# A change to a kernel

A Trainium2 kernel in raw Bass. Each change is traced through the code before it is run; then its result is given, and at the end why.

## The inputs

From the reference program:

~~~python
kernel_name = 'mk_adaln_d1_jaxref_r8_c516b9'
~~~

The reference program's inputs, by name, type and shape:

~~~text
L0_attn_x: float32 [2, 512, 256]
L0_attn_in_proj_w: float32 [1288, 256]
L0_attn_conv_w: float32 [768, 1, 4]
L0_attn_conv_b: float32 [768]
L0_attn_A_log: float32 [8]
L0_attn_D: float32 [8]
L0_attn_dt_bias: float32 [8]
L0_attn_norm_w: float32 [512]
L0_attn_out_proj_w: float32 [256, 512]
L0_ffn_Wg: float32 [256, 8]
L0_ffn_W1: float32 [8, 256, 352]
L0_ffn_W3: float32 [8, 256, 352]
L0_ffn_W2: float32 [8, 352, 256]
L0_ffn_sw1: float32 [256, 352]
L0_ffn_sw3: float32 [256, 352]
L0_ffn_sw2: float32 [352, 256]
L0_c: float32 [2, 256]
L0_wmod: float32 [256, 1536]
~~~

## The kernel

This version passes the check below. Parts that the changes do not touch are left out, as marked.

~~~python
from contextlib import ExitStack
import concourse.bass as bass
from concourse import mybir
P = 128
D = 256
KD = D // P
NB = 2
L = 512
NT = NB * L // P
TB = L // P
DI = 512
MD = DI // P
NH = 8
HD = DI // NH
NS = 128
Q = 64
NQ = P // Q
TAPS = 4
MC = MD + 2
DPROJ = 2 * DI + 2 * NS + NH
NE = 8
EB = 4
CAP = NB * L // NE
HID = 352
JH = 3
HJ = [0, P, HID - P]
DUP = HJ[1] + P - HJ[2]
EPS = 1e-5
C_CW = 0
C_CB = C_CW + MC * TAPS
C_NW = C_CB + MC
C_D = C_NW + MD
C_AL = C_D + MD
C_DB = C_AL + NH
C_C = C_DB + NH
C_WG = C_C + KD * NB
NPACK = C_WG + KD * NE
SA, CA, GA, SB, CB, GB = range(6)
def build(nc, x, in_w, out_w, pack, wmod, w1, w3, w2, sw1, sw3, sw2, out):
    f32, bf16, i32 = mybir.dt.float32, mybir.dt.bfloat16, mybir.dt.int32
    ALU, ACT, AX = mybir.AluOpType, mybir.ActivationFunctionType, mybir.AxisListType
    mod_rows = nc.dram_tensor("mod_rows", (NB, 4, D), f32, kind="Internal").ap()
    xd = nc.dram_tensor("xd", (NE * CAP + NB * L, D), f32, kind="Internal").ap()
    oe = nc.dram_tensor("oe", (NE * CAP, D), f32, kind="Internal").ap()
    with ExitStack() as ctx:
        def sb(name, shape, dt=f32):
            return ctx.enter_context(nc.sbuf_tensor(name, shape, dt))
        def sem(name):
            return ctx.enter_context(nc.semaphore(name))
        ident = sb("ident", [P, P])
# ... lines 51 to 92 left out
        xcT = sb("xcT", [P, MC, NB * L])
        zs = sb("zs", [P, MD, NB * L])
        NDT = NT * NH
# ... lines 96 to 102 left out
        expa = sb("expa", [P, NH])
        a = sb("a", [P, NT, NH])
        dec = sb("dec", [P, NB, 2 + NQ, TB, NH])
        wm_flat = wm[:, :, :].rearrange("p k n -> p (k n)")
        win_flat = win[:, :, :].rearrange("p k n -> p (k n)")
        al = sb("al", [P, 2, NH, Q])
        btok = sb("btok", [P, 2, NS])
        gm = sb("gm", [P, 2, Q])
        lm = wm_flat[:, 0:2 * NH * Q].rearrange("p (r h l) -> p r h l", r=2, h=NH)
        xdt = wm_flat[:, 2 * DI:4 * DI].rearrange("p (r n) -> p r n", r=2)
        stdec = wm_flat[:, 4 * DI:6 * DI].rearrange("p (q n) -> p q n", q=NQ)
        xdd = win_flat[:, 0:2 * DI].rearrange("p (r n) -> p r n", r=2)
        y = win_flat[:, 2 * DI:4 * DI].rearrange("p (r n) -> p r n", r=2)
        yoff = win_flat[:, 4 * DI:5 * DI]
        st = sb("st", [P, 2, NQ, DI])
# ... lines 118 to 151 left out
        gath = xcT[:, 0:2, :].rearrange("p m (t d) -> p (m t) d", d=D)
        res = xcT[:, 2:4, :].rearrange("p m (t d) -> p (m t) d", d=D)
        bank = [ctx.enter_context(nc.psum_tensor(f"bank{i}", [P, 512], f32))[:, :] for i in range(8)]
        SEG, XY, BG, YD, YOFF, MISC = 0, 2, 3, 4, 5, 7
        ST = [1, 6]
        proj_bank = [2, 3, 4, 5]
        mc_ps = bank[6][:, 0:2 * NB * KD]
        dt_ps = bank[7][:, 0:NDT]
        out_ps = bank[MISC][:, 0:D]
        small_ps = bank[ST[0]][:, 0:(2 + NQ) * TB * NH]
        ssq_ps = bank[MISC][:, 352:352 + NT]
        lg_ps = bank[MISC][:, 360:360 + NT * NE]
        pos_ps = bank[YD][:, 0:NT * NE]
        b_ps = bank[BG][:, 0:P]
        g_ps = bank[BG][:, P:P + Q]
        h2T_ps = bank[BG][:, 2 * P:4 * P]
        up_bank = [(0, 1), (5, 6)]
        down_bank = [3, 4]
        xdT_bank = [XY, MISC]
        sd_bank = [0, 1, 5, 6]
        s_pack, s_x = sem("pack_in"), [sem("x0_in"), sem("x1_in")]
        s_wma, s_wmb = sem("wmod_a_in"), sem("wmod_b_in")
# ... lines 174 to 181 left out
        s_al, s_xdd, s_sdec, s_yg = sem("a_masked"), sem("x_decayed"), sem("state_decayed"), sem("y_gated")
        s_rr, s_rstd2, s_shg, s_pad = sem("rrms"), sem("rstd2"), sem("shared_gated"), sem("w2_pads")
        s_sc, s_hT, s_tap, s_xc, s_zs = sem("silu_c"), sem("hT"), sem("first_tap"), sem("conv_silu"), sem("z_silu")
        s_mraw, s_dec, s_l, s_btok = sem("mod_rows_raw"), sem("decays"), sem("decay_matrix"), sem("b_tokens")
        s_sq, s_h2T = sem("y_squared"), sem("h2T")
# ... lines 187 to 189 left out
        s_nabs, s_dt, s_wog = sem("neg_abs"), sem("time_steps"), sem("wo_gated")
        s_m, s_xdt, s_gm = sem("m_matrix"), sem("x_dt"), sem("g_masked")
        s_yoffe, s_y, s_st = sem("yoff_scaled"), sem("y_sum"), sem("states")
        s_sqs, s_cent = sem("squares_summed"), sem("x_centred")
        s_ydx, s_rv, s_x1, s_ve2, s_h2 = sem("y_plus_dx"), sem("mean_square"), sem("x1"), sem("variance2"), sem("h2_rows")
        s_sh, s_oh, s_dest, s_gate = sem("logits_shifted"), sem("one_hot"), sem("slots"), sem("gates")
        s_act, s_oes, s_fin = sem("up_act"), sem("expert_rows"), sem("final_rows")
        p_mc, p_mt, p_hT, p_dt, p_proj = sem("p_mod_cols"), sem("p_mod_rows"), sem("p_hT"), sem("p_dt"), sem("p_proj")
        p_small, p_xtok, p_bg, p_seg = sem("p_small"), sem("p_x_tokens"), sem("p_b_g"), sem("p_seg")
        p_yd, p_yoff, p_st, p_yT, p_ssq, p_out = sem("p_y_diag"), sem("p_y_off"), sem("p_state"), sem("p_yT"), sem("p_sum_squares"), sem("p_out")
        p_h2T, p_lg, p_pos = sem("p_h2T"), sem("p_logits"), sem("p_positions")
        p_up, p_xdT, p_dn, p_sd = sem("p_up"), sem("p_slots_T"), sem("p_down"), sem("p_shared_down")
        block = ctx.enter_context(nc.Block())
        def tok(c):
            return slice(c * P, (c + 1) * P)
        def seq(b):
            return slice(b * L, (b + 1) * L)
        def decays_before(c, q):
            return NQ * c + q + 1 - (c // TB + 1)
        PROJ = [0, 1, MC, 2, 3, MC + 1, 4, 5, MC + 2, MC + 3]
        NPROJ = MC + MD
        def place(b, q):
            return b * NPROJ + PROJ.index(q)
        UPS = [("shared", b, j) for b in range(NB) for j in range(JH)] + [("expert", e, 0) for e in range(NE)]
        NSH = NB * JH
# ... lines 215 to 240 left out
            def load_expert(e):
                q = e % EB
                if e >= EB:
                    sp.wait_ge(p_dn, e - EB + 1)
                sp.dma_start(ew1[:, q, :, :], w1[e].rearrange("(k p) n -> p k n", p=P)).then_inc(s_ew[e], 16)
                sp.dma_start(ew3[:, q, :, :], w3[e].rearrange("(k p) n -> p k n", p=P)).then_inc(s_ew[e], 16)
                sp.dma_start(ew2[:, q, 0:2, :], w2[e, 0:2 * P, :].rearrange("(j p) n -> p j n", p=P)).then_inc(s_ew[e], 16)
                sp.dma_start(ew2[DUP:P, q, 2, :], w2[e, 2 * P:HID, :]).then_inc(s_ew[e], 16)
# ... lines 249 to 266 left out
        def _(pool):
            chained = [0]
            def then_wait(ins):
                chained[0] += 1
                ins.then_inc(s_pc, 1)
                pool.wait_ge(s_pc, chained[0])
# ... lines 273 to 326 left out
            pool.memset(ew2[0:DUP, :, 2, :], 0.0).then_inc(s_pad, 1)
            def masked_a(c):
                if c >= 2:
                    pool.wait_ge(p_seg, c - 1)
                pool.tensor_tensor(al[:, c % 2, :, :], le[:, :].unsqueeze(1).to_broadcast([P, NH, Q]),
                                   a[:, c, :].unsqueeze(2).to_broadcast([P, NH, Q]), ALU.mult).then_inc(s_al, 1)
            def rest_decay(c):
                pool.wait_ge(s_xdt, c + 1)
                pool.wait_ge(s_dec, c // TB + 1)
                if c >= 2:
                    pool.wait_ge(p_st, NQ * (c - 1))
                pool.tensor_tensor(xdd[:, c % 2, :].rearrange("p (h d) -> p h d", h=NH),
                                   xdt[:, c % 2, :].rearrange("p (h d) -> p h d", h=NH),
                                   dec[:, c // TB, 1, c % TB, :].unsqueeze(2).to_broadcast([P, NH, HD]),
                                   ALU.mult).then_inc(s_xdd, 1)
            def decayed_state(c, q):
                if c % TB == 0 and q == 0:
                    return
                pool.wait_ge(s_st, NQ * c + q)
                before = st[:, c % 2, 0, :] if q else st[:, (c - 1) % 2, NQ - 1, :]
                pool.tensor_tensor(stdec[:, q, :].rearrange("p (h d) -> p h d", h=NH),
                                   before.rearrange("p (h d) -> p h d", h=NH),
                                   dec[:, c // TB, 2 + q, c % TB, :].unsqueeze(2).to_broadcast([P, NH, HD]),
                                   ALU.mult).then_inc(s_sdec, 1)
            def gated(c):
                pool.wait_ge(s_ydx, c + 1)
                pool.wait_ge(s_zs, MD * (c // TB + 1))
                if c >= 2:
                    pool.wait_ge(p_out, c - 1)
                pool.tensor_tensor(yg[:, c % 2, :, :], ydx[:, c % 2, :, :], zs[:, :, tok(c)], ALU.mult).then_inc(s_yg, 1)
            pool.wait_ge(s_dt, 1)
            masked_a(0)
            masked_a(1)
            rest_decay(0)
            decayed_state(0, 1)
            def gated_shared_weights(b):
                pool.wait_ge(s_rowin, 16)
                pool.wait_ge(s_sh2, 32)
                pool.wait_ge(s_pad, 1)
                pool.tensor_tensor(shw2g[:, b, :, :], shw2[:, :, :],
                                   mrow[:, b, GB - GA, :].unsqueeze(1).to_broadcast([P, JH, D]),
                                   ALU.mult).then_inc(s_shg, 1)
            def rrms(c):
                pool.wait_ge(s_rv, c + 1)
                pool.tensor_tensor(rr[:, c:c + 1], rv[:, c:c + 1], neg_half[:, 0:1], ALU.pow).then_inc(s_rr, 1)
            def norm2(c):
                pool.wait_ge(s_ve2, c + 1)
                pool.tensor_tensor(rstd2[:, c:c + 1], ve2[:, c:c + 1], neg_half[:, 0:1], ALU.pow).then_inc(s_rstd2, 1)
            def scatter(b):
                pool.wait_ge(s_dest, b + 1)
                pool.wait_ge(s_zeroed, 16 * NE)
                for t in range(b * TB, (b + 1) * TB):
                    pool.indirect_dma_start(out=xd, out_offset=bass.IndirectOffsetOnAxis(ap=dest[:, t:t + 1], axis=0),
                                            in_=h2[:, t, :], in_offset=None).then_inc(s_scat, 16)
            for c in range(NT):
                if c + 1 < NT:
                    rest_decay(c + 1)
                    decayed_state(c + 1, 0)
                if c >= 2:
                    rrms(c - 2)
                if c + 2 < NT:
                    masked_a(c + 2)
                if c >= 2:
                    norm2(c - 2)
                if c >= 1:
                    gated(c - 1)
                if c + 1 < NT:
                    decayed_state(c + 1, 1)
                if 2 <= c < 2 + NB:
                    gated_shared_weights(c - 2)
            gated(NT - 1)
# ... lines 398 to 407 left out
        def _(act):
# ... lines 409 to 411 left out
            def hT_out(b):
                for k in range(KD):
                    act.wait_ge(p_hT, KD * b + k + 1)
                    act.activation(hT[:, k, seq(b)], bank[k], ACT.Identity,
                                   bias=mcol[:, (SA * NB + b) * KD + k:(SA * NB + b) * KD + k + 1],
                                   scale=mcol[:, (CA * NB + b) * KD + k:(CA * NB + b) * KD + k + 1]).then_inc(s_hT, 1)
            def first_tap(b, m):
                n, i = place(b, m), b * MC + m
                act.wait_ge(p_proj, n + 1)
                if i >= 3:
                    act.wait_ge(s_xc, i - 2)
                act.activation(acc[:, i % 3, :], bank[proj_bank[n % 4]], ACT.Identity,
                               bias=pk[:, C_CB + m:C_CB + m + 1],
                               scale=pk[:, C_CW + m * TAPS + TAPS - 1:C_CW + m * TAPS + TAPS]).then_inc(s_tap, 1)
            def conv_silu(i):
                b, m = divmod(i, MC)
                act.wait_ge(s_conv, i + 1)
                act.activation(xcT[:, m, seq(b)], acc[:, i % 3, :], ACT.Silu).then_inc(s_xc, 1)
            def z_silu(b, m):
                n = place(b, MC + m)
                act.wait_ge(p_proj, n + 1)
                act.activation(zs[:, m, seq(b)], bank[proj_bank[n % 4]], ACT.Silu).then_inc(s_zs, 1)
# ... lines 434 to 452 left out
            def decays(b):
                act.wait_ge(p_small, b + 1)
                act.activation(dec[:, b, :, :, :].rearrange("p q t h -> p (q t h)"), small_ps, ACT.Exp).then_inc(s_dec, 1)
            def decay_matrix(c):
                act.wait_ge(p_seg, c + 1)
                if c >= 2:
                    act.wait_ge(p_yd, c - 1)
                act.activation(lm[:, c % 2, :, :].rearrange("p h l -> p (h l)"),
                               bank[SEG], ACT.Exp).then_inc(s_l, 1)
            def b_tokens(c):
                act.wait_ge(p_bg, c + 1)
                if c >= 2:
                    act.wait_ge(p_st, NQ * (c - 1))
                act.activation(btok[:, c % 2, :], b_ps, ACT.Copy).then_inc(s_btok, 1)
            def y_squared(c):
                act.wait_ge(s_yg, c + 1)
                if c >= 2:
                    act.wait_ge(s_sqs, c - 1)
                act.activation(sq[:, c % 2, :, :].rearrange("p m n -> p (m n)"),
                               yg[:, c % 2, :, :].rearrange("p m n -> p (m n)"), ACT.Square).then_inc(s_sq, 1)
            def h2T_out(t):
                act.wait_ge(p_h2T, t + 1)
                act.activation(h2T[:, :, tok(t)], h2T_ps.rearrange("p (k n) -> p k n", k=KD), ACT.Copy).then_inc(s_h2T, 1)
            def up_silu(u):
                kind, e, j = UPS[u]
                act.wait_ge(p_up, u + 1)
                if u >= 2:
                    act.wait_ge(s_act, u - 1)
                n = L if kind == "shared" else JH * P
                act.activation(sg[:, u % 2, 0:n], bank[up_bank[u % 2][0]][:, 0:n], ACT.Silu).then_inc(s_sg, 1)
            def slots_T(e):
                act.wait_ge(p_xdT, e + 1)
                if e >= 2:
                    act.wait_ge(p_up, NSH + e - 1)
                act.activation(xdT[:, e % 2, :, :].rearrange("p k n -> p (k n)"),
                               bank[xdT_bank[e % 2]][:, 0:KD * P], ACT.Copy).then_inc(s_xdT, 1)
            decays(0)
            b_tokens(0)
            decay_matrix(0)
            for c in range(NT):
                if c + 1 < NT:
                    if (c + 1) % TB == 0:
                        decays((c + 1) // TB)
                    b_tokens(c + 1)
                    decay_matrix(c + 1)
                if c >= 3:
                    h2T_out(c - 3)
                if c >= 1:
                    y_squared(c - 1)
            y_squared(NT - 1)
            up_silu(0)
            h2T_out(NT - 3)
# ... lines 505 to 518 left out
        def _(dve):
            vec = nc.vector
            chained = [0]
            def then_wait(ins):
                chained[0] += 1
                ins.then_inc(s_vc, 1)
                dve.wait_ge(s_vc, chained[0])
# ... lines 526 to 539 left out
            def conv(b, m):
                n, i = place(b, m), b * MC + m
                dve.wait_ge(s_tap, i + 1)
                ps = bank[proj_bank[n % 4]]
                for s in range(1, TAPS):
                    w = C_CW + m * TAPS + TAPS - 1 - s
                    ins = vec.scalar_tensor_tensor(acc[:, i % 3, s:L], ps[:, 0:L - s], pk[:, w:w + 1],
                                                   acc[:, i % 3, s:L], ALU.mult, ALU.add)
                    if s < TAPS - 1:
                        then_wait(ins)
                ins.then_inc(s_conv, 1)
# ... lines 551 to 585 left out
            def gated_out_weights(b):
                dve.wait_ge(s_rowin, 16)
                dve.wait_ge(s_wo, 16)
                for m in range(MD):
                    vec.scalar_tensor_tensor(wog[:, b, m, :], wo[:, m, :], pk[:, C_NW + m:C_NW + m + 1],
                                             mrow[:, b, 0, :], ALU.mult, ALU.mult).then_inc(s_wog, 1)
            def x_dt(c):
                dve.wait_ge(p_xtok, c + 1)
                if c >= 2:
                    dve.wait_ge(p_yd, c - 1)
                    dve.wait_ge(s_xdd, c - 1)
                vec.tensor_tensor(xdt[:, c % 2, :].rearrange("p (h d) -> p h d", h=NH),
                                  bank[XY].rearrange("p (h d) -> p h d", h=NH),
                                  dt[:, c, :].unsqueeze(2).to_broadcast([P, NH, HD]), ALU.mult).then_inc(s_xdt, 1)
            def g_masked(c):
                dve.wait_ge(s_btok, c + 1)
                vec.tensor_tensor(gm[:, c % 2, :], g_ps, le[:, :], ALU.mult).then_inc(s_gm, 1)
            def m_matrix(c):
                dve.wait_ge(s_l, c + 1)
                dve.wait_ge(s_gm, c + 1)
                vec.tensor_tensor(lm[:, c % 2, :, :], lm[:, c % 2, :, :],
                                  gm[:, c % 2, :].unsqueeze(1).to_broadcast([P, NH, Q]), ALU.mult).then_inc(s_m, 1)
            def y_off(c):
                dve.wait_ge(p_yoff, c + 1)
                dve.wait_ge(s_dec, c // TB + 1)
                vec.tensor_tensor(yoff.rearrange("p (h d) -> p h d", h=NH),
                                  bank[YOFF].rearrange("p (h d) -> p h d", h=NH),
                                  dec[:, c // TB, 0, c % TB, :].unsqueeze(2).to_broadcast([P, NH, HD]),
                                  ALU.mult).then_inc(s_yoffe, 1)
            def y_sum(c):
                dve.wait_ge(s_yoffe, c + 1)
                dve.wait_ge(p_yd, c + 1)
                if c >= 2:
                    dve.wait_ge(p_yT, c - 1)
                vec.tensor_tensor(y[:, c % 2, :], yoff, bank[YD], ALU.add).then_inc(s_y, 1)
            def state(c, q):
                dve.wait_ge(p_st, NQ * c + q + 1)
                if c >= 2:
                    dve.wait_ge(p_yoff, c - 1)
                if c % TB == 0 and q == 0:
                    vec.tensor_copy(st[:, c % 2, q, :], bank[ST[q]]).then_inc(s_st, 1)
                    return
                dve.wait_ge(s_sdec, decays_before(c, q))
                vec.tensor_tensor(st[:, c % 2, q, :], stdec[:, q, :], bank[ST[q]], ALU.add).then_inc(s_st, 1)
            def y_plus_dx(c):
                dve.wait_ge(p_yT, c + 1)
                if c >= 2:
                    dve.wait_ge(s_yg, c - 1)
                for m in range(MD):
                    ins = vec.scalar_tensor_tensor(ydx[:, c % 2, m, :], xcT[:, m, tok(c)], pk[:, C_D + m:C_D + m + 1],
                                                   bank[XY][:, m * P:(m + 1) * P], ALU.mult, ALU.add)
                ins.then_inc(s_ydx, 1)
            def squares_summed(t):
                dve.wait_ge(s_sq, t + 1)
                if t >= 2:
                    dve.wait_ge(p_ssq, t - 1)
                vec.tensor_reduce(sqs[:, t % 2, :], sq[:, t % 2, :, :].rearrange("p m n -> p n m"),
                                  AX.X, ALU.add).then_inc(s_sqs, 1)
            def mean_square(t):
                dve.wait_ge(p_ssq, t + 1)
                vec.tensor_scalar(rv[:, t:t + 1], ssq_ps[:, t:t + 1], 1.0 / DI, EPS, ALU.mult, ALU.add).then_inc(s_rv, 1)
            def x1_stats(t):
                dve.wait_ge(s_rr, t + 1)
                vec.scalar_tensor_tensor(xs[:, t, :], out_ps, rr[:, t:t + 1], xs[:, t, :],
                                         ALU.mult, ALU.add).then_inc(s_x1, 1)
                dve.wait_ge(s_x1, t + 1)
                then_wait(vec.bn_stats(stats2[:, :], xs[:, t, :]))
                then_wait(vec.bn_aggr(mv2[:, t, :], stats2[:, :]))
                vec.tensor_scalar(ve2[:, t:t + 1], mv2[:, t, 1:2], EPS, None, ALU.add).then_inc(s_ve2, 1)
                vec.scalar_tensor_tensor(cent[:, :], xs[:, t, :], mv2[:, t, 0:1], mrow[:, t // TB, CB - GA, :],
                                         ALU.subtract, ALU.mult).then_inc(s_cent, 1)
            def h2_rows(t):
                dve.wait_ge(s_cent, t + 1)
                dve.wait_ge(s_rstd2, t + 1)
                vec.scalar_tensor_tensor(h2[:, t, :], cent[:, :], rstd2[:, t:t + 1], mrow[:, t // TB, SB - GA, :],
                                         ALU.mult, ALU.add).then_inc(s_h2, 1)
            def route(b):
                ts, n = slice(b * TB, (b + 1) * TB), [P, TB, NE]
                lg = lg_ps.rearrange("p (t e) -> p t e", e=NE)[:, ts, :]
                dve.wait_ge(p_lg, (b + 1) * TB)
                then_wait(vec.tensor_reduce(mx[:, ts], lg, AX.X, ALU.max))
                ins = vec.tensor_tensor(sh[:, ts, :], lg, mx[:, ts].unsqueeze(2).to_broadcast(n), ALU.subtract)
                ins.then_inc(s_sh, 1)
                dve.wait_ge(s_sh, b + 1)
                then_wait(vec.scalar_tensor_tensor(cand[:, ts, :], sh[:, ts, :], 0.0, rank[:, :, :], ALU.is_ge, ALU.mult))
                then_wait(vec.tensor_reduce(best[:, ts], cand[:, ts, :], AX.X, ALU.max))
                then_wait(vec.tensor_tensor(oh[:, ts, :], cand[:, ts, :], best[:, ts].unsqueeze(2).to_broadcast(n), ALU.is_equal))
                for t in range(b * TB, (b + 1) * TB):
                    if t == 0:
                        ins = vec.memset(pre[:, 0, :], 0.0)
                    else:
                        ins = vec.tensor_tensor(pre[:, t, :], pre[:, t - 1, :], oh[:, t - 1, :], ALU.add)
                    if t % TB < TB - 1:
                        then_wait(ins)
                ins.then_inc(s_oh, 1)
                then_wait(vec.tensor_tensor(offs[:, ts, :], oh[:, ts, :], slot0[:, :, :], ALU.mult))
                then_wait(vec.tensor_reduce(off[:, ts], offs[:, ts, :], AX.X, ALU.add))
            def slots(b):
                ts = slice(b * TB, (b + 1) * TB)
                dve.wait_ge(p_pos, b + 1)
                then_wait(vec.tensor_tensor(cnts[:, ts, :], pos_ps.rearrange("p (t e) -> p t e", e=NE)[:, ts, :],
                                            oh[:, ts, :], ALU.mult))
                then_wait(vec.tensor_reduce(cnt[:, ts], cnts[:, ts, :], AX.X, ALU.add))
                vec.tensor_scalar(keep[:, ts], cnt[:, ts], float(CAP), None, ALU.is_le)
                then_wait(vec.tensor_tensor(flat[:, ts], cnt[:, ts], off[:, ts], ALU.add))
                then_wait(vec.tensor_tensor(dlt[:, ts], flat[:, ts], spill[:, ts], ALU.subtract))
                then_wait(vec.tensor_tensor(dlt[:, ts], dlt[:, ts], keep[:, ts], ALU.mult))
                vec.tensor_tensor(src[:, ts], flat[:, ts], keep[:, ts], ALU.mult)
                vec.tensor_tensor(dest[:, ts], dlt[:, ts], spill[:, ts], ALU.add).then_inc(s_dest, 1)
            dve.wait_ge(s_const, 1)
            x_dt(0)
            g_masked(0)
            state(0, 0)
            for c in range(NT):
                m_matrix(c)
                state(c, 1)
                if c + 1 < NT:
                    x_dt(c + 1)
                    g_masked(c + 1)
                if c >= 2:
                    squares_summed(c - 2)
                    mean_square(c - 2)
                y_off(c)
                if c >= 2:
                    x1_stats(c - 2)
                if c == NT - 1:
                    route(0)
                y_sum(c)
                if c < NB:
                    gated_out_weights(c)
                if c >= 1:
                    y_plus_dx(c - 1)
                if c + 1 < NT:
                    state(c + 1, 0)
                if c >= 2:
                    h2_rows(c - 2)
            def up_act(u):
                kind, e, j = UPS[u]
                dve.wait_ge(s_sg, u + 1)
                g, w = bank[up_bank[u % 2][1]], sg[:, u % 2, :]
                if kind == "shared":
                    vec.tensor_tensor(shact[:, j, seq(e)], w, g, ALU.mult).then_inc(s_act, 1)
                else:
                    if e >= 2:
                        dve.wait_ge(p_dn, e - 1)
                    vec.tensor_tensor(eact[:, e % 2, :, :].rearrange("p j n -> p (j n)"), w[:, 0:JH * P],
                                      g[:, 0:JH * P], ALU.mult).then_inc(s_act, 1)
# ... lines 733 to 763 left out
        def _(pe):
            mm = pe.matmul
            pe.wait_ge(s_sc, 1)
            def transposed_x(b):
                pe.wait_ge(s_xn, TB * (b + 1))
                for k in range(KD):
                    if b:
                        pe.wait_ge(s_hT, k + 1)
                    for i in range(TB):
                        ins = pe.transpose(bank[k][:, i * P:(i + 1) * P], xn[:, b * TB + i, k * P:(k + 1) * P], ident[:, :])
                    ins.then_inc(p_hT, 1)
            def wait_read(n):
                b, i = divmod(n, NPROJ)
                if PROJ[i] < MC:
                    pe.wait_ge(s_conv, b * MC + PROJ[i] + 1)
                else:
                    pe.wait_ge(s_zs, b * MD + PROJ[i] - MC + 1)
            def project(b, q):
                n = place(b, q)
                col = DI + q * P if q < MC else (q - MC) * P
                if n >= 4:
                    wait_read(n - 4)
                for k in range(KD):
                    ins = mm(bank[proj_bank[n % 4]], win[:, k, col:col + P], hT[:, k, seq(b)],
                             start=(k == 0), stop=(k == KD - 1))
                ins.then_inc(p_proj, 1)
# ... lines 790 to 820 left out
            def small(b):
                if b == 0:
                    pe.wait_ge(s_dt, 1)
                    pe.wait_ge(s_mraw, 2)
                else:
                    pe.wait_ge(s_st, NQ * (TB - 1) + 1)
                n = TB * NH
                rhs = a[:, b * TB:(b + 1) * TB, :].rearrange("p t h -> p (t h)")
                for q, lhs in enumerate((le2[:, :], gt2[:, :], half[:, 0, :], half[:, 1, :])):
                    ins = mm(small_ps[:, q * n:(q + 1) * n], lhs, rhs, start=True, stop=True)
                ins.then_inc(p_small, 1)
            def prep(c):
                b = c // TB
                pe.wait_ge(s_xc, MC * (b + 1))
                if c == 0:
                    for n in range(NB * NPROJ - 4, NB * NPROJ - 2):
                        wait_read(n)
                if c >= 1:
                    pe.wait_ge(s_xdt, c)
                if c >= 3:
                    pe.wait_ge(s_ydx, c - 2)
                for m in range(MD):
                    ins = pe.transpose(bank[XY][:, m * P:(m + 1) * P], xcT[:, m, tok(c)], ident[:, :])
                ins.then_inc(p_xtok, 1)
                if c >= 1:
                    pe.wait_ge(s_gm, c)
                if c >= 5:
                    pe.wait_ge(s_h2T, c - 4)
                pe.transpose(b_ps, xcT[:, MD, tok(c)], ident[:, :])
                for q in range(NQ):
                    cols = slice(c * P + q * Q, c * P + (q + 1) * Q)
                    ins = mm(g_ps[q * Q:(q + 1) * Q, :], xcT[:, MD, cols], xcT[:, MD + 1, cols], start=True, stop=True)
                ins.then_inc(p_bg, 1)
                pe.wait_ge(s_al, c + 1)
                if c >= 1:
                    pe.wait_ge(s_l, c)
                mm(bank[SEG], gt2[:, :], al[:, c % 2, :, :].rearrange("p h l -> p (h l)"),
                   start=True, stop=True).then_inc(p_seg, 1)
            def state_sums(c):
                pe.wait_ge(s_dec, c // TB + 1)
                pe.wait_ge(s_btok, c + 1)
                pe.wait_ge(s_xdd, c + 1)
                for q in range(NQ):
                    rows = slice(q * Q, (q + 1) * Q)
                    if c >= 1:
                        pe.wait_ge(s_st, NQ * (c - 1) + q + 1)
                    mm(bank[ST[q]], btok[rows, c % 2, :], xdd[rows, c % 2, :], start=True, stop=True).then_inc(p_st, 1)
            def off_diagonal(c):
                if c == 0:
                    for n in range(NB * NPROJ - 2, NB * NPROJ):
                        wait_read(n)
                else:
                    pe.wait_ge(s_yoffe, c)
                for q in range(NQ):
                    rows = slice(q * Q, (q + 1) * Q)
                    pe.wait_ge(s_st, NQ * c + q + 1)
                    ins = mm(bank[YOFF][rows, :], xcT[:, MD + 1, c * P + q * Q:c * P + (q + 1) * Q], st[:, c % 2, q, :],
                             start=True, stop=True)
                ins.then_inc(p_yoff, 1)
            def diagonal(c):
                pe.wait_ge(s_m, c + 1)
                if c >= 1:
                    pe.wait_ge(s_y, c)
                for q in range(NQ):
                    rows = slice(q * Q, (q + 1) * Q)
                    for h in range(NH):
                        ins = mm(bank[YD][rows, h * HD:(h + 1) * HD], lm[rows, c % 2, h, :],
                                 xdt[rows, c % 2, h * HD:(h + 1) * HD], start=True, stop=True)
                ins.then_inc(p_yd, 1)
            def y_transposed(c):
                pe.wait_ge(s_y, c + 1)
                pe.wait_ge(s_xdt, min(c + 3, NT))
                if c >= 1:
                    pe.wait_ge(s_ydx, c)
                for m in range(MD):
                    ins = pe.transpose(bank[XY][:, m * P:(m + 1) * P], y[:, c % 2, m * P:(m + 1) * P], ident[:, :])
                ins.then_inc(p_yT, 1)
            def out_project(c):
                b = c // TB
                pe.wait_ge(s_wog, MD * (b + 1))
                if c >= 1:
                    pe.wait_ge(s_x1, c)
                pe.wait_ge(s_yg, c + 1)
                for m in range(MD):
                    ins = mm(out_ps, yg[:, c % 2, m, :], wog[:, b, m, :], start=(m == 0), stop=(m == MD - 1))
                ins.then_inc(p_out, 1)
                pe.wait_ge(s_sqs, c + 1)
                mm(ssq_ps[:, c:c + 1], sqs[:, c % 2, :], ones[:, 0:1], start=True, stop=True).then_inc(p_ssq, 1)
            def h2_transposed(t):
                pe.wait_ge(s_h2, t + 1)
                pe.wait_ge(s_gm, min(t + 5, NT))
                if t >= 1:
                    pe.wait_ge(s_h2T, t)
                for k in range(KD):
                    ins = pe.transpose(h2T_ps[:, k * P:(k + 1) * P], h2[:, t, k * P:(k + 1) * P], ident[:, :])
                ins.then_inc(p_h2T, 1)
            def logits(t):
                pe.wait_ge(s_h2T, t + 1)
                pe.wait_ge(s_x1, min(t + 2, NT))
                if t >= TB:
                    pe.wait_ge(s_sh, 1)
                for k in range(KD):
                    ins = mm(lg_ps[:, t * NE:(t + 1) * NE], h2T[:, k, tok(t)], pk[:, C_WG + k * NE:C_WG + (k + 1) * NE],
                             start=(k == 0), stop=(k == KD - 1))
                ins.then_inc(p_lg, 1)
            def positions(b):
                pe.wait_ge(s_oh, b + 1)
                pe.wait_ge(s_y, NT)
                if b == 1:
                    pe.wait_ge(s_dest, 1)
                n = TB * NE
                ps = pos_ps[:, b * n:(b + 1) * n]
                ts = slice(b * TB, (b + 1) * TB)
                mm(ps, le_b[:, :], oh[:, ts, :].rearrange("p t e -> p (t e)"), start=True, stop=False)
                mm(ps, ones_b[:, :], pre[:, ts, :].rearrange("p t e -> p (t e)"), start=False, stop=True).then_inc(p_pos, 1)
            def up_shared(u):
                _, b, j = UPS[u]
                if u == 0:
                    pe.wait_ge(s_shw, 32)
                    pe.wait_ge(s_l, NT)
                if u == 1:
                    pe.wait_ge(s_y, NT)
                if u >= 2:
                    pe.wait_ge(s_act, u - 1)
                pe.wait_ge(s_h2T, TB * (b + 1))
                for q, w in enumerate((shw1, shw3)):
                    for k in range(KD):
                        ins = mm(bank[up_bank[u % 2][q]], w[:, k, HJ[j]:HJ[j] + P], h2T[:, k, seq(b)],
                                 start=(k == 0), stop=(k == KD - 1))
                ins.then_inc(p_up, 1)
            def slots_transposed(e):
                pe.wait_ge(s_xg, 16 * (e // 4 + 1))
                if e == 1:
                    pe.wait_ge(s_dest, NB)
                if e >= 2:
                    pe.wait_ge(s_xdT, e - 1)
                for k in range(KD):
                    ins = pe.transpose(bank[xdT_bank[e % 2]][:, k * P:(k + 1) * P],
                                       xg[:, e, k * P:(k + 1) * P], ident[:, :])
                ins.then_inc(p_xdT, 1)
            def up_expert(e):
                u = NSH + e
                pe.wait_ge(s_ew[e], 64)
                pe.wait_ge(s_xdT, e + 1)
                pe.wait_ge(s_act, u - 1)
                for q, w in enumerate((ew1, ew3)):
                    for j in range(JH):
                        for k in range(KD):
                            ins = mm(bank[up_bank[u % 2][q]][:, j * P:(j + 1) * P], w[:, e % EB, k, HJ[j]:HJ[j] + P],
                                     xdT[:, e % 2, k, :], start=(k == 0), stop=(k == KD - 1))
                ins.then_inc(p_up, 1)
            def down_expert(e):
                pe.wait_ge(s_act, NSH + e + 1)
                pe.wait_ge(s_pad, 1)
                if e >= 2:
                    pe.wait_ge(s_oes, e - 1)
                for j in range(JH):
                    ins = mm(bank[down_bank[e % 2]][:, 0:D], eact[:, e % 2, j, :], ew2[:, e % EB, j, :],
                             start=(j == 0), stop=(j == JH - 1))
                ins.then_inc(p_dn, 1)
            def down_shared(t):
                pe.wait_ge(s_shg, NB)
                pe.wait_ge(s_act, len(UPS))
                if t >= 4:
                    pe.wait_ge(s_fin, t - 3)
                for j in range(JH):
                    ins = mm(bank[sd_bank[t % 4]][:, 0:D], shact[:, j, tok(t)], shw2g[:, t // TB, j, :],
                             start=(j == 0), stop=(j == JH - 1))
                ins.then_inc(p_sd, 1)
            small(0)
            prep(0)
            state_sums(0)
            for c in range(NT):
                if c + 1 < NT:
                    if (c + 1) % TB == 0:
                        small((c + 1) // TB)
                    prep(c + 1)
                if c >= 2:
                    out_project(c - 2)
                off_diagonal(c)
                if c >= 3:
                    h2_transposed(c - 3)
                diagonal(c)
                if c >= 1:
                    y_transposed(c - 1)
                if c + 1 < NT:
                    state_sums(c + 1)
                if c >= 3:
                    logits(c - 3)
            y_transposed(NT - 1)
            out_project(NT - 2)
            up_shared(0)
            h2_transposed(NT - 3)
            positions(0)
            logits(NT - 3)
            out_project(NT - 1)
            h2_transposed(NT - 2)
            up_shared(1)
            logits(NT - 2)
            h2_transposed(NT - 1)
# ... lines 1021 to 1035 left out
def kernel(L0_attn_x, L0_attn_in_proj_w, L0_attn_conv_w, L0_attn_conv_b, L0_attn_A_log, L0_attn_D,
# ... lines 1037 to 1041 left out
    def blocks(m):
        m = np.asarray(m)
        m = m.reshape(-1, P, int(np.prod(m.shape[1:])) if m.ndim > 1 else 1)
        return m.transpose(1, 0, 2).reshape(P, -1)
# ... lines 1046 to 1050 left out
    ins = {
        "x": L0_attn_x, "in_w": np.asarray(L0_attn_in_proj_w).T, "out_w": np.asarray(L0_attn_out_proj_w).T,
        "pack": pack, "wmod": L0_wmod, "w1": L0_ffn_W1, "w3": L0_ffn_W3, "w2": L0_ffn_W2,
        "sw1": L0_ffn_sw1, "sw3": L0_ffn_sw3, "sw2": L0_ffn_sw2,
    }
    nc = bacc.Bacc("TRN2", target_bir_lowering=False, num_devices=1)
    arrays, aps = {}, {}
    for name, value in ins.items():
        value = np.ascontiguousarray(value)
        arrays[f"in_{name}"] = value
        aps[name] = nc.dram_tensor(f"in_{name}", value.shape, mybir.dt.from_np(value.dtype), kind="ExternalInput").ap()
    aps["out"] = nc.dram_tensor("out_x", (NB, L, D), mybir.dt.float32, kind="ExternalOutput").ap()
# ... lines 1063 to 1065 left out
~~~

## The check

Each version is built for the chip and then run in the instruction-level simulator with its race detector on. The run must end, and the outputs must be finite and agree with the reference within bounds. A version can fail by a data race, a semaphore race, a deadlock, NaN or inf, wrong values, a read of memory that it has not written, or a refusal by the build. The simulator fills memory that was never written with NaN and refuses most reads of bytes that still belong to an earlier tile. The race detector takes semaphore waits and drains, with what follows from them, as order. Queue order serves between TensorE's matmuls and transposes, except in the row-tile case below; on another engine it does not order a compute instruction's write after an earlier compute instruction's read, whatever the distance. It also counts as data races, when nothing orders them, two engines on one PSUM bank and 32-partition quadrant, reads included; two matmuls from different row tiles of one tiling mode into one bank and quadrant; and two Pool instructions in which different Q7 cores both read or both write the same 16 partitions, the cores being counted from each operand's start partition. A wait on an engine's compute instruction covers its earlier compute instructions. Most reads of SBUF or PSUM bytes last written under another tensor's name are refused, padding included.

## Change 1, to the kernel above

~~~diff
--- before.py
+++ after.py
@@ -103,6 +103,7 @@
         expa = sb("expa", [P, NH])
         a = sb("a", [P, NT, NH])
         dec = sb("dec", [P, NB, 2 + NQ, TB, NH])
+        dtd = sb("dtd", [P, NT, NH])
         wm_flat = wm[:, :, :].rearrange("p k n -> p (k n)")
         win_flat = win[:, :, :].rearrange("p k n -> p (k n)")
         al = sb("al", [P, 2, NH, Q])
@@ -152,13 +153,12 @@
         gath = xcT[:, 0:2, :].rearrange("p m (t d) -> p (m t) d", d=D)
         res = xcT[:, 2:4, :].rearrange("p m (t d) -> p (m t) d", d=D)
         bank = [ctx.enter_context(nc.psum_tensor(f"bank{i}", [P, 512], f32))[:, :] for i in range(8)]
-        SEG, XY, BG, YD, YOFF, MISC = 0, 2, 3, 4, 5, 7
-        ST = [1, 6]
+        SEG, ST, X, BG, YD, YOFF, YT, MISC = range(8)
         proj_bank = [2, 3, 4, 5]
         mc_ps = bank[6][:, 0:2 * NB * KD]
         dt_ps = bank[7][:, 0:NDT]
         out_ps = bank[MISC][:, 0:D]
-        small_ps = bank[ST[0]][:, 0:(2 + NQ) * TB * NH]
+        small_ps = bank[YT][:, 0:(2 + NQ) * TB * NH]
         ssq_ps = bank[MISC][:, 352:352 + NT]
         lg_ps = bank[MISC][:, 360:360 + NT * NE]
         pos_ps = bank[YD][:, 0:NT * NE]
@@ -167,7 +167,7 @@
         h2T_ps = bank[BG][:, 2 * P:4 * P]
         up_bank = [(0, 1), (5, 6)]
         down_bank = [3, 4]
-        xdT_bank = [XY, MISC]
+        xdT_bank = [X, MISC]
         sd_bank = [0, 1, 5, 6]
         s_pack, s_x = sem("pack_in"), [sem("x0_in"), sem("x1_in")]
         s_wma, s_wmb = sem("wmod_a_in"), sem("wmod_b_in")
@@ -190,7 +190,7 @@
         s_nabs, s_dt, s_wog = sem("neg_abs"), sem("time_steps"), sem("wo_gated")
         s_m, s_xdt, s_gm = sem("m_matrix"), sem("x_dt"), sem("g_masked")
         s_yoffe, s_y, s_st = sem("yoff_scaled"), sem("y_sum"), sem("states")
-        s_sqs, s_cent = sem("squares_summed"), sem("x_centred")
+        s_dtd, s_sqs, s_cent = sem("dt_decayed"), sem("squares_summed"), sem("x_centred")
         s_ydx, s_rv, s_x1, s_ve2, s_h2 = sem("y_plus_dx"), sem("mean_square"), sem("x1"), sem("variance2"), sem("h2_rows")
         s_sh, s_oh, s_dest, s_gate = sem("logits_shifted"), sem("one_hot"), sem("slots"), sem("gates")
         s_act, s_oes, s_fin = sem("up_act"), sem("expert_rows"), sem("final_rows")
@@ -330,15 +330,6 @@
                     pool.wait_ge(p_seg, c - 1)
                 pool.tensor_tensor(al[:, c % 2, :, :], le[:, :].unsqueeze(1).to_broadcast([P, NH, Q]),
                                    a[:, c, :].unsqueeze(2).to_broadcast([P, NH, Q]), ALU.mult).then_inc(s_al, 1)
-            def rest_decay(c):
-                pool.wait_ge(s_xdt, c + 1)
-                pool.wait_ge(s_dec, c // TB + 1)
-                if c >= 2:
-                    pool.wait_ge(p_st, NQ * (c - 1))
-                pool.tensor_tensor(xdd[:, c % 2, :].rearrange("p (h d) -> p h d", h=NH),
-                                   xdt[:, c % 2, :].rearrange("p (h d) -> p h d", h=NH),
-                                   dec[:, c // TB, 1, c % TB, :].unsqueeze(2).to_broadcast([P, NH, HD]),
-                                   ALU.mult).then_inc(s_xdd, 1)
             def decayed_state(c, q):
                 if c % TB == 0 and q == 0:
                     return
@@ -357,8 +348,6 @@
             pool.wait_ge(s_dt, 1)
             masked_a(0)
             masked_a(1)
-            rest_decay(0)
-            decayed_state(0, 1)
             def gated_shared_weights(b):
                 pool.wait_ge(s_rowin, 16)
                 pool.wait_ge(s_sh2, 32)
@@ -379,19 +368,17 @@
                     pool.indirect_dma_start(out=xd, out_offset=bass.IndirectOffsetOnAxis(ap=dest[:, t:t + 1], axis=0),
                                             in_=h2[:, t, :], in_offset=None).then_inc(s_scat, 16)
             for c in range(NT):
-                if c + 1 < NT:
-                    rest_decay(c + 1)
-                    decayed_state(c + 1, 0)
-                if c >= 2:
-                    rrms(c - 2)
+                decayed_state(c, 1)
                 if c + 2 < NT:
                     masked_a(c + 2)
+                if c + 1 < NT:
+                    decayed_state(c + 1, 0)
+                if c >= 2:
+                    rrms(c - 2)
+                if c >= 1:
+                    gated(c - 1)
                 if c >= 2:
                     norm2(c - 2)
-                if c >= 1:
-                    gated(c - 1)
-                if c + 1 < NT:
-                    decayed_state(c + 1, 1)
                 if 2 <= c < 2 + NB:
                     gated_shared_weights(c - 2)
             gated(NT - 1)
@@ -464,6 +451,25 @@
                 if c >= 2:
                     act.wait_ge(p_st, NQ * (c - 1))
                 act.activation(btok[:, c % 2, :], b_ps, ACT.Copy).then_inc(s_btok, 1)
+            def heads_scaled(out, ps, scale):
+                for h in range(NH):
+                    cols = slice(h * HD, (h + 1) * HD)
+                    ins = act.activation(out[:, cols], ps[:, cols], ACT.Copy, scale=scale[:, h:h + 1])
+                return ins
+            def x_dt(c):
+                act.wait_ge(p_xtok, c + 1)
+                if c >= 2:
+                    act.wait_ge(p_yd, c - 1)
+                heads_scaled(xdt[:, c % 2, :], bank[X], dt[:, c, :]).then_inc(s_xdt, 1)
+                act.wait_ge(s_dtd, c // TB + 1)
+                if c >= 2:
+                    act.wait_ge(p_st, NQ * (c - 1))
+                heads_scaled(xdd[:, c % 2, :], bank[X], dtd[:, c, :]).then_inc(s_xdd, 1)
+            def y_off(c):
+                act.wait_ge(p_yoff, c + 1)
+                if c >= 1:
+                    act.wait_ge(s_y, c)
+                heads_scaled(yoff, bank[YOFF], dec[:, c // TB, 0, c % TB, :]).then_inc(s_yoffe, 1)
             def y_squared(c):
                 act.wait_ge(s_yg, c + 1)
                 if c >= 2:
@@ -489,16 +495,19 @@
             decays(0)
             b_tokens(0)
             decay_matrix(0)
+            x_dt(0)
             for c in range(NT):
+                if c + 1 == TB:
+                    decays(1)
                 if c + 1 < NT:
-                    if (c + 1) % TB == 0:
-                        decays((c + 1) // TB)
                     b_tokens(c + 1)
                     decay_matrix(c + 1)
+                    x_dt(c + 1)
+                y_off(c)
+                if c >= 1:
+                    y_squared(c - 1)
                 if c >= 3:
                     h2T_out(c - 3)
-                if c >= 1:
-                    y_squared(c - 1)
             y_squared(NT - 1)
             up_silu(0)
             h2T_out(NT - 3)
@@ -589,14 +598,10 @@
                 for m in range(MD):
                     vec.scalar_tensor_tensor(wog[:, b, m, :], wo[:, m, :], pk[:, C_NW + m:C_NW + m + 1],
                                              mrow[:, b, 0, :], ALU.mult, ALU.mult).then_inc(s_wog, 1)
-            def x_dt(c):
-                dve.wait_ge(p_xtok, c + 1)
-                if c >= 2:
-                    dve.wait_ge(p_yd, c - 1)
-                    dve.wait_ge(s_xdd, c - 1)
-                vec.tensor_tensor(xdt[:, c % 2, :].rearrange("p (h d) -> p h d", h=NH),
-                                  bank[XY].rearrange("p (h d) -> p h d", h=NH),
-                                  dt[:, c, :].unsqueeze(2).to_broadcast([P, NH, HD]), ALU.mult).then_inc(s_xdt, 1)
+            def dt_decayed(b):
+                dve.wait_ge(s_dec, b + 1)
+                ts = slice(b * TB, (b + 1) * TB)
+                vec.tensor_tensor(dtd[:, ts, :], dt[:, ts, :], dec[:, b, 1, :, :], ALU.mult).then_inc(s_dtd, 1)
             def g_masked(c):
                 dve.wait_ge(s_btok, c + 1)
                 vec.tensor_tensor(gm[:, c % 2, :], g_ps, le[:, :], ALU.mult).then_inc(s_gm, 1)
@@ -605,13 +610,6 @@
                 dve.wait_ge(s_gm, c + 1)
                 vec.tensor_tensor(lm[:, c % 2, :, :], lm[:, c % 2, :, :],
                                   gm[:, c % 2, :].unsqueeze(1).to_broadcast([P, NH, Q]), ALU.mult).then_inc(s_m, 1)
-            def y_off(c):
-                dve.wait_ge(p_yoff, c + 1)
-                dve.wait_ge(s_dec, c // TB + 1)
-                vec.tensor_tensor(yoff.rearrange("p (h d) -> p h d", h=NH),
-                                  bank[YOFF].rearrange("p (h d) -> p h d", h=NH),
-                                  dec[:, c // TB, 0, c % TB, :].unsqueeze(2).to_broadcast([P, NH, HD]),
-                                  ALU.mult).then_inc(s_yoffe, 1)
             def y_sum(c):
                 dve.wait_ge(s_yoffe, c + 1)
                 dve.wait_ge(p_yd, c + 1)
@@ -623,17 +621,17 @@
                 if c >= 2:
                     dve.wait_ge(p_yoff, c - 1)
                 if c % TB == 0 and q == 0:
-                    vec.tensor_copy(st[:, c % 2, q, :], bank[ST[q]]).then_inc(s_st, 1)
+                    vec.tensor_copy(st[:, c % 2, q, :], bank[ST]).then_inc(s_st, 1)
                     return
                 dve.wait_ge(s_sdec, decays_before(c, q))
-                vec.tensor_tensor(st[:, c % 2, q, :], stdec[:, q, :], bank[ST[q]], ALU.add).then_inc(s_st, 1)
+                vec.tensor_tensor(st[:, c % 2, q, :], stdec[:, q, :], bank[ST], ALU.add).then_inc(s_st, 1)
             def y_plus_dx(c):
                 dve.wait_ge(p_yT, c + 1)
                 if c >= 2:
                     dve.wait_ge(s_yg, c - 1)
                 for m in range(MD):
                     ins = vec.scalar_tensor_tensor(ydx[:, c % 2, m, :], xcT[:, m, tok(c)], pk[:, C_D + m:C_D + m + 1],
-                                                   bank[XY][:, m * P:(m + 1) * P], ALU.mult, ALU.add)
+                                                   bank[YT][:, m * P:(m + 1) * P], ALU.mult, ALU.add)
                 ins.then_inc(s_ydx, 1)
             def squares_summed(t):
                 dve.wait_ge(s_sq, t + 1)
@@ -693,32 +691,32 @@
                 vec.tensor_tensor(src[:, ts], flat[:, ts], keep[:, ts], ALU.mult)
                 vec.tensor_tensor(dest[:, ts], dlt[:, ts], spill[:, ts], ALU.add).then_inc(s_dest, 1)
             dve.wait_ge(s_const, 1)
-            x_dt(0)
+            dt_decayed(0)
             g_masked(0)
             state(0, 0)
             for c in range(NT):
+                if c >= 2:
+                    squares_summed(c - 2)
+                if c + 1 == TB:
+                    dt_decayed(1)
                 m_matrix(c)
                 state(c, 1)
+                if c >= 1:
+                    y_plus_dx(c - 1)
                 if c + 1 < NT:
-                    x_dt(c + 1)
                     g_masked(c + 1)
                 if c >= 2:
-                    squares_summed(c - 2)
                     mean_square(c - 2)
-                y_off(c)
-                if c >= 2:
                     x1_stats(c - 2)
+                if c + 1 < NT:
+                    state(c + 1, 0)
+                if c >= 2:
+                    h2_rows(c - 2)
                 if c == NT - 1:
                     route(0)
                 y_sum(c)
                 if c < NB:
                     gated_out_weights(c)
-                if c >= 1:
-                    y_plus_dx(c - 1)
-                if c + 1 < NT:
-                    state(c + 1, 0)
-                if c >= 2:
-                    h2_rows(c - 2)
             def up_act(u):
                 kind, e, j = UPS[u]
                 dve.wait_ge(s_sg, u + 1)
@@ -823,7 +821,7 @@
                     pe.wait_ge(s_dt, 1)
                     pe.wait_ge(s_mraw, 2)
                 else:
-                    pe.wait_ge(s_st, NQ * (TB - 1) + 1)
+                    pe.wait_ge(s_ydx, TB - 2)
                 n = TB * NH
                 rhs = a[:, b * TB:(b + 1) * TB, :].rearrange("p t h -> p (t h)")
                 for q, lhs in enumerate((le2[:, :], gt2[:, :], half[:, 0, :], half[:, 1, :])):
@@ -836,11 +834,9 @@
                     for n in range(NB * NPROJ - 4, NB * NPROJ - 2):
                         wait_read(n)
                 if c >= 1:
-                    pe.wait_ge(s_xdt, c)
-                if c >= 3:
-                    pe.wait_ge(s_ydx, c - 2)
+                    pe.wait_ge(s_xdd, c)
                 for m in range(MD):
-                    ins = pe.transpose(bank[XY][:, m * P:(m + 1) * P], xcT[:, m, tok(c)], ident[:, :])
+                    ins = pe.transpose(bank[X][:, m * P:(m + 1) * P], xcT[:, m, tok(c)], ident[:, :])
                 ins.then_inc(p_xtok, 1)
                 if c >= 1:
                     pe.wait_ge(s_gm, c)
@@ -856,15 +852,13 @@
                     pe.wait_ge(s_l, c)
                 mm(bank[SEG], gt2[:, :], al[:, c % 2, :, :].rearrange("p h l -> p (h l)"),
                    start=True, stop=True).then_inc(p_seg, 1)
-            def state_sums(c):
-                pe.wait_ge(s_dec, c // TB + 1)
+            def state_sum(c, q):
                 pe.wait_ge(s_btok, c + 1)
                 pe.wait_ge(s_xdd, c + 1)
-                for q in range(NQ):
-                    rows = slice(q * Q, (q + 1) * Q)
-                    if c >= 1:
-                        pe.wait_ge(s_st, NQ * (c - 1) + q + 1)
-                    mm(bank[ST[q]], btok[rows, c % 2, :], xdd[rows, c % 2, :], start=True, stop=True).then_inc(p_st, 1)
+                if c >= 1 or q:
+                    pe.wait_ge(s_st, NQ * c + q)
+                rows = slice(q * Q, (q + 1) * Q)
+                mm(bank[ST], btok[rows, c % 2, :], xdd[rows, c % 2, :], start=True, stop=True).then_inc(p_st, 1)
             def off_diagonal(c):
                 if c == 0:
                     for n in range(NB * NPROJ - 2, NB * NPROJ):
@@ -889,11 +883,12 @@
                 ins.then_inc(p_yd, 1)
             def y_transposed(c):
                 pe.wait_ge(s_y, c + 1)
-                pe.wait_ge(s_xdt, min(c + 3, NT))
                 if c >= 1:
                     pe.wait_ge(s_ydx, c)
+                if c == TB - 2:
+                    pe.wait_ge(s_dec, NB)
                 for m in range(MD):
-                    ins = pe.transpose(bank[XY][:, m * P:(m + 1) * P], y[:, c % 2, m * P:(m + 1) * P], ident[:, :])
+                    ins = pe.transpose(bank[YT][:, m * P:(m + 1) * P], y[:, c % 2, m * P:(m + 1) * P], ident[:, :])
                 ins.then_inc(p_yT, 1)
             def out_project(c):
                 b = c // TB
@@ -904,7 +899,10 @@
                 for m in range(MD):
                     ins = mm(out_ps, yg[:, c % 2, m, :], wog[:, b, m, :], start=(m == 0), stop=(m == MD - 1))
                 ins.then_inc(p_out, 1)
+            def sum_squares(c):
                 pe.wait_ge(s_sqs, c + 1)
+                if c >= 1:
+                    pe.wait_ge(s_x1, c)
                 mm(ssq_ps[:, c:c + 1], sqs[:, c % 2, :], ones[:, 0:1], start=True, stop=True).then_inc(p_ssq, 1)
             def h2_transposed(t):
                 pe.wait_ge(s_h2, t + 1)
@@ -938,8 +936,10 @@
                 if u == 0:
                     pe.wait_ge(s_shw, 32)
                     pe.wait_ge(s_l, NT)
+                    pe.wait_ge(s_st, NQ * NT)
                 if u == 1:
-                    pe.wait_ge(s_y, NT)
+                    pe.wait_ge(s_yoffe, NT)
+                    pe.wait_ge(s_ydx, NT)
                 if u >= 2:
                     pe.wait_ge(s_act, u - 1)
                 pe.wait_ge(s_h2T, TB * (b + 1))
@@ -989,30 +989,34 @@
                 ins.then_inc(p_sd, 1)
             small(0)
             prep(0)
-            state_sums(0)
+            state_sum(0, 0)
             for c in range(NT):
+                state_sum(c, 1)
                 if c + 1 < NT:
-                    if (c + 1) % TB == 0:
-                        small((c + 1) // TB)
                     prep(c + 1)
-                if c >= 2:
+                if c >= 1:
+                    y_transposed(c - 1)
+                if c >= 2:
+                    sum_squares(c - 2)
                     out_project(c - 2)
                 off_diagonal(c)
+                if c + 1 < NT:
+                    state_sum(c + 1, 0)
                 if c >= 3:
                     h2_transposed(c - 3)
                 diagonal(c)
-                if c >= 1:
-                    y_transposed(c - 1)
-                if c + 1 < NT:
-                    state_sums(c + 1)
                 if c >= 3:
                     logits(c - 3)
+                if c + 2 == TB:
+                    small(1)
             y_transposed(NT - 1)
+            sum_squares(NT - 2)
             out_project(NT - 2)
             up_shared(0)
             h2_transposed(NT - 3)
             positions(0)
             logits(NT - 3)
+            sum_squares(NT - 1)
             out_project(NT - 1)
             h2_transposed(NT - 2)
             up_shared(1)
~~~

### Trace

1. Hunks in order.
- New SBUF `dtd` [P, NT, NH].
- Bank map becomes SEG 0, ST 1, X 2, BG 3, YD 4, YOFF 5, YT 6, MISC 7; `small_ps` moves from bank 1 to bank 6; `xdT_bank` stays 2 and 7.
- New semaphore `s_dtd`.
- Pool loses `rest_decay` with its waits on `s_xdt`, `s_dec`, `p_st`; its loop is reordered.
- ACT gains `heads_scaled`, `x_dt` (writes xdt, xdd) and `y_off`; `decays(1)` goes to trip 3.
- DVE loses `x_dt` and `y_off`, gains `dt_decayed`; `state` uses one bank; `y_plus_dx` reads YT; the loop is reordered.
- PE: `small(1)` waits `s_ydx`; `prep` waits `s_xdd`; `state_sum` is split per q; `y_transposed` uses YT; `sum_squares` is split out of `out_project` and issued before it; `up_shared` waits are changed; the loop is reordered.

2. Operands. `ACT.Copy` with `scale=scale[:, h:h+1]` is an ACTIVATE with a [P,1] pointer scale in SBUF, PSUM input and SBUF output. The Trainium skill's page on ScalarE activation LUTs gives scale as an immediate or a per-partition pointer operand. `dtd` costs 8·8·4 = 256 bytes per partition. Nothing here is illegal on the page.

3. Who orders `dt` before ACT's first `x_dt(0)`? `p_xtok` ≥ 1 comes from `prep(0)`, and PE passed `pe.wait_ge(s_dt, 1)` in `small(0)` first. `dtd[:, 0:4]` is written by `dt_decayed(0)` after `s_dec` ≥ 1, and ACT waits `s_dtd` ≥ 1. For c=4, ACT waits `s_dtd` ≥ 2, from DVE trip 3. Each byte is written under its own name first.

4. Removed Pool wait on `s_dec`. `decayed_state(0,1)` reads `dec` after `s_st` ≥ 1, set by `state(0,0)`, which follows DVE's `s_dec` wait in `dt_decayed(0)`. `decayed_state(4,1)` waits `s_st` ≥ 9, set in DVE trip 3 after `dt_decayed(1)`. ACT's own read in `y_off(c)` follows `p_yoff`, which follows `s_st`, so the same chain serves the same-engine read.

5. One ST bank, row tiles 0 and 64. `state_sum(c,q)` waits `s_st` ≥ 2c+q: (0,1) waits 1, (4,0) waits 8, (7,1) waits 15. Each value is the completed read of the preceding sum, so the two row tiles cannot overlap in bank 1. `decays_before` gives 1 for (0,1), 2 for (1,0), 7 for (3,1) and 8 for (4,1), matching Pool's issue order.

6. Bank 6. `small(0)` is read by `decays(0)`; `y_transposed(0)` waits `s_y` ≥ 1, which follows DVE's wait for `s_dec` ≥ 1. `small(1)`, at the end of PE trip 2, waits `s_ydx` ≥ 2, so `y_plus_dx(1)` has read YT. `y_transposed(2)` waits `s_dec` ≥ 2. The earlier use as `mc_ps` is read in lines left out.

7. Buffers xdt, xdd, yoff. `x_dt(c)` waits `p_yd` ≥ c-1 for xdt and `p_st` ≥ 2(c-1) for xdd: at c=2 these are 1 and 2, the last readers of that slot. `prep(c)` waits `s_xdd` ≥ c before rewriting bank X, after both ACT reads. `y_off(c)` waits `s_y` ≥ c, the reader of the single yoff. `diagonal` reads xdt after `state_sum` waited `s_xdd`, which ACT issues later than `s_xdt`.

8. Cycles, trip 3. PE: `state_sum(3,1)`, `prep(4)`, `y_transposed(2)`, `sum_squares(1)`, `out_project(1)`, `off_diagonal(3)`. DVE: `squares_summed(1)` needs `s_sq` ≥ 2 from ACT trip 2, then `dt_decayed(1)` needs `decays(1)`, whose `p_small` ≥ 2 came at the end of PE trip 2. `y_transposed(2)` needs `s_y` ≥ 3 from DVE trip 2. `state(3,1)` needs `p_st` ≥ 8 from PE's first step and Pool's decay. Pool `rrms(1)` needs `mean_square(1)`, which needs `p_ssq` ≥ 2. No trip waits on a later trip, so no cycle appears in the printed loops.

9. MISC, bank 7, which holds `out_ps` and `ssq_ps`. Does anything keep DVE off the bank while `out_project(t)` writes it? Before the change, `out_project` issued the `out_ps` matmuls and then the `ssq_ps` matmul that increments `p_ssq`, so `p_ssq` ≥ t+1 covered both. Now the loop issues `sum_squares(c - 2)` and then `out_project(c - 2)`.

10. Run it at c=2, t=0. PE issues the one-column matmul and `p_ssq` becomes 1. `out_project(0)` waits `s_wog` ≥ 4 and `s_yg` ≥ 1; both can already hold, since `s_yg` = 1 is what led to `y_squared(0)` and `s_sqs` = 1. With c=0 there is no `s_x1` wait. Its four matmuls then write `bank[MISC][:, 0:D]`, all four quadrants. Meanwhile DVE passes `dve.wait_ge(p_ssq, t + 1)` in `mean_square(0)` and reads `ssq_ps[:, 0:1]`, the same bank and quadrants. PE never waits for `s_rv`, and DVE never waits for `p_out`. The Trainium skill's PSUM page counts disjoint columns of one bank and quadrant as colliding.

11. Does a later wait cover `x1_stats(0)`, which reads `out_ps`? It waits only `s_rr` ≥ 1, which Pool raises after `s_rv` ≥ 1, which follows `p_ssq` ≥ 1. That increment now precedes the `out_ps` matmuls on PE, so it covers none of them. The other DVE waits of trip 2 are `p_st` ≥ 6, `p_yT` ≥ 2 and, through `s_btok`, `p_bg` ≥ 4, all from PE work before `out_project(0)`. `p_out` is waited on only by Pool's `gated(c)`, with value c-1, which at trip 2 (c=1) is not applied at all. The read of `out_ps` is therefore unordered with its write too, in every trip.

12. `sum_squares(c)` waits `s_x1` ≥ c, which protects its own write from the previous `x1_stats`, but not the pair in steps 10 and 11. For t=1, `out_project(1)` waits `s_x1` ≥ 1, again the previous token.

13. Remaining places. `up_shared(0)` waits `s_st` ≥ 16 for bank 1; `up_shared(1)` waits `s_yoffe` and `s_ydx` ≥ 8 for banks 5 and 6. Bank 3 keeps its `s_gm` and `s_h2T` guards: `prep(5)` waits `s_h2T` ≥ 1. The DVE tail lies in lines left out.

14. Weighing. The unordered pairs on bank 7, `mean_square(0)` and `x1_stats(0)` against `out_project(0)`, exist on every schedule and are met at trip 2. Stale or unwritten `out_ps` data would be only a consequence that depends on timing. The forecast is a data race on PSUM bank 7.

Verdict before the run: it fails with a data race (chance of passing: 4 in 100).

### Result

The version failed with a data race.

~~~text
PsumBankConflict: PSUM bank conflict (core 0): DVE READ(bank7) and the earlier PE WRITE(bank7) both use PSUM bank 7, partitions 0-31, and nothing orders them: the earlier instruction is PE instruction #175 and engine DVE is only synchronized with PE instructions through #171.
Prior Instruction I-1760 :  PE Matmult out=[dt.float32@bank7_set:[[512, 128], [1, 256]]] in=[dt.float32@wog_set+768:[[2048, 128], [1, 256]], dt.float32@yg_set+384:[[1024, 128], [1, 128]]] start_tensor_calc=False stop_tensor_calc=True tile_size=(128, 128) tile_position=(0, 0)  update:S[p_out]++1
Current Instruction I-1062 : DVE TensorScalarPtr wait:S[p_sum_squares]>=1 out=[dt.float32@rv_set:[[8, 128], [1, 1]]] in=[dt.float32@bank7_set+352:[[512, 128], [1, 1]], 0.001953125, 0.00001] op0=AluOpType.mult reverse0=False op1=AluOpType.add reverse1=False apply_transpose=False is_tensor_scalar_addr=False is_scalar_tensor_tensor=False is_tensor_tensor_scan=False negate_second_output=False  update:S[mean_square]++1
~~~

## Trying a fix

Steps 9 to 11 found it: PE instruction #175, I-1760, is the last matmul of `out_project(0)`, and I-1062 is `mean_square(0)` behind `p_sum_squares` >= 1, covering PE only through #171. A `p_out` wait there also orders `x1_stats` and keeps the early `sum_squares`.

~~~diff
--- before.py
+++ after.py
@@ -642,4 +642,5 @@
             def mean_square(t):
                 dve.wait_ge(p_ssq, t + 1)
+                dve.wait_ge(p_out, t + 1)
                 vec.tensor_scalar(rv[:, t:t + 1], ssq_ps[:, t:t + 1], 1.0 / DI, EPS, ALU.mult, ALU.add).then_inc(s_rv, 1)
             def x1_stats(t):
~~~

`p_out` >= t+1 covers the four `out_ps` matmuls and the `ssq_ps` matmul before them; `x1_stats(t)` follows in DVE order. The next bank 7 writes wait on `s_x1`. The new risk is a cycle: `out_project(t)` needs `gated(t)`, one Pool trip before `rrms(t)`, and weights from DVE trips 0 and 1, so none closes in the printed loops. The left-out DVE tail and a hidden second fault remain. Chance of passing: 88 in 100.

The patched version passed the check.

The run confirms that `p_out` ≥ t+1 in `mean_square(t)` orders both DVE reads after `out_project(t)` and closes no cycle in the check, left-out tail included; the patched version was not run on a chip. It cures the fault: the read of `out_ps` has to follow `out_project(t)`, and the read of `ssq_ps` has to be ordered with those matmuls one way or the other. `sum_squares` stays early, but `mean_square` cannot overlap `out_project`. The `p_ssq` wait beside it is now implied.

## Why change 1 failed

The rule is the check's: two engines on one PSUM bank and quadrant need order, reads included, and a wait on an engine's compute instruction covers that instruction, that engine's earlier compute instructions and what those had waited for. Before the change the `ssq_ps` matmul came last in `out_project`, so `p_ssq` covered the whole group.

On a chip. A chip could be harmed too: the PSUM page says a matmul write and a VectorE read in one bank and quadrant, disjoint columns included, raise `PSUM_COLLISION` when they coincide and the read mostly returns wrong data. The unordered `x1_stats` read could also take stale sums (not run).

The trace in hindsight. The forecast was right, and steps 9 and 10 decided it. Step 11's second pair, the read of `out_ps` in `x1_stats`, was not reported separately; the patched version does not have it, since DVE passes the `p_out` wait in `mean_square` first. The passing run also bears out steps 5 to 8 as far as the checker goes: the single ST bank, YT in bank 6, the single `yoff` and the absence of a cycle. The earlier use of bank 6 (step 6) and the DVE tail (step 13) rested on left-out lines. Two details are off, without effect on the forecast. Step 1 says that `decays(1)` goes to trip 3, but the old ACT loop also issued it at c=3. Step 11's claim about the other DVE waits of trip 2 holds only for those ahead of `x1_stats(0)`: later in that trip `state(3, 0)` waits `p_st` ≥ 7, from a matmul that PE issues after `out_project(0)`. Its list also leaves out `p_yoff` ≥ 1 and, through `s_l`, `p_seg` ≥ 3, which likewise come from PE work before `out_project(0)`.

To carry over. When a change splits or reorders matmuls that share one PSUM bank, check which matmul carries the semaphore the reader waits on, and whether every other write to that bank and quadrant that can meet the read is issued before it or ordered by another wait.
